# A change to a kernel

A Trainium2 kernel in Tile for eight cores. Each change is traced through the code before it is run; then its result is given, and at the end why.

## The inputs

From the reference program:

~~~python
kernel_name = 'mk_adj_resnorm_d4_adj_r2_2de0ff'
~~~

The reference program's inputs, by name, type and shape, before any split over the cores:

~~~text
x: bfloat16 [8, 1024, 128]
adj: bfloat16 [1024, 1024]
L0_gnn_W: bfloat16 [128, 128]
L0_gnn_b_lin: bfloat16 [128]
L0_gnn_b: bfloat16 [128]
L1_gnn_W1: bfloat16 [128, 256]
L1_gnn_W2: bfloat16 [256, 512]
L1_gnn_W3: bfloat16 [512, 128]
L2_gnn_W1: bfloat16 [256, 128]
L2_gnn_b1: bfloat16 [256]
L2_gnn_g1: bfloat16 [256]
L2_gnn_be1: bfloat16 [256]
L2_gnn_W2: bfloat16 [128, 256]
L2_gnn_b2: bfloat16 [128]
L2_gnn_g2: bfloat16 [128]
L2_gnn_be2: bfloat16 [128]
L3_gnn_W: bfloat16 [128, 384]
~~~

## The kernel

This version passes the check below. Parts that the changes do not touch are left out, as marked.

~~~python
import numpy as np
import concourse.bass as bass
import concourse.tile as tile
from concourse import mybir
BF = mybir.dt.bfloat16
F = mybir.dt.float32
U32 = mybir.dt.uint32
AF = mybir.ActivationFunctionType
ALU = mybir.AluOpType
AX = mybir.AxisListType
ET = mybir.EngineType
EPS = 1e-5
GROUPS = [list(range(8))]
SAFE = 24414.0 / 2
SHIFT = 25.0
LO, HI = 4.0e-36, 2.0e37
def input_shard_spec():
    return {"x": (("core_a", "core_b", "hbm"), None, None)}
def kernel(tc, ins, outs):
    with tc.manual_schedule(engines={ET.PE, ET.Activation, ET.DVE, ET.Pool, ET.SP}):
        body(tc, ins, outs)
def body(tc, ins, outs):
    nc = tc.nc
    out = outs[0]
    PE, ACT, DVE, POOL = nc.tensor, nc.scalar, nc.vector, nc.gpsimd
    PSUM = bass.MemoryType.PSUM
    pid = POOL.partition_id()
    def mm(o, l, r, start, stop, skip=False):
        return PE.matmul(o, l, r, start=start, stop=stop, skip_group_check=skip)
    def sl(c, w=512):
        return slice(c * w, c * w + w)
    with tc.tile_pool(name="cst", bufs=1) as cst:
        sbg = tc.tile_pool(name="sb0", bufs=1, side="right")
        sb = sbg.__enter__()
        ACT.preload_act_table_set("natural_log_exp_and_others")
        ident = cst.tile([128, 128], BF, name="ident")
        DVE.memset(ident[:], 1.0)
        POOL.affine_select(out=ident[:], in_=ident[:], compare_op=ALU.is_equal, fill=0.0, base=0,
                           pattern=[[-1, 128]], channel_multiplier=1)
        onesf = cst.tile([128, 1], F, name="onesf")
        DVE.memset(onesf[:], 1.0)
        minus = cst.tile([128, 1], F, name="minus")
        DVE.memset(minus[:], -1.0)
        lbias = cst.tile([128, 1], F, name="lbias")
        DVE.memset(lbias[:], -SHIFT)
        nident = cst.tile([128, 128], BF, name="nident")
        POOL.tensor_scalar(nident[:], ident[:], -2.0 ** 60, 0.0, ALU.mult, ALU.add)
        ones = cst.tile([128, 128], BF, name="ones")
        DVE.memset(ones[:], 1.0)
        epst = cst.tile([128, 1], F, name="epst")
        DVE.memset(epst[:], EPS)
        xn = cst.tile([128, 8, 128], BF, name="xn")
        xv = ins["x"][0].rearrange("(p t) c -> p t c", t=8)
        nc.sync.dma_start(out=xn[:, 0:4, :], in_=xv[:, 0:4, :])
        nc.scalar.dma_start(out=xn[:, 4:8, :], in_=xv[:, 4:8, :])
        W0 = cst.tile([128, 128], BF, name="W0")
        nc.scalar.dma_start(out=W0[:], in_=ins["L0_gnn_W"][:, :])
        def col(name, key, k, eng):
            t = cst.tile([128, k], BF, name=name)
            eng.dma_start(out=t[:], in_=ins[key].rearrange("(k p) -> p k", p=128))
            return t
        Aall = cst.tile([128, 8, 1024], BF, name="Aall")
        A = [Aall[:, t, :] for t in range(8)]
# ... lines 64 to 68 left out
        brow = cst.tile([128, 2, 128], BF, name="brow")
        nc.scalar.dma_start(out=brow[:, 0, :], in_=ins["L0_gnn_b_lin"].rearrange("(o c) -> o c", o=1).broadcast_to([128, 128]))
        nc.scalar.dma_start(out=brow[:, 1, :], in_=ins["L0_gnn_b"].rearrange("(o c) -> o c", o=1).broadcast_to([128, 128]))
        W1 = cst.tile([128, 256], BF, name="W1")
        nc.sync.dma_start(out=W1[:], in_=ins["L1_gnn_W1"][:, :])
        W2 = cst.tile([128, 2, 512], BF, name="W2")
        nc.sync.dma_start(out=W2[:], in_=ins["L1_gnn_W2"].rearrange("(k p) h -> p k h", p=128))
        W3 = cst.tile([128, 4, 128], BF, name="W3")
        nc.sync.dma_start(out=W3[:], in_=ins["L1_gnn_W3"].rearrange("(k p) h -> p k h", p=128))
        B1 = cst.tile([128, 2, 128], BF, name="B1")
        nc.sync.dma_start(out=B1[:], in_=ins["L2_gnn_W1"].rearrange("(k p) h -> p k h", p=128))
        B2 = cst.tile([128, 256], BF, name="B2")
        nc.sync.dma_start(out=B2[:], in_=ins["L2_gnn_W2"][:, :])
        WQ = cst.tile([128, 384], BF, name="WQ")
# ... lines 83 to 87 left out
        ATall = cst.tile([128, 8, 1024], BF, name="ATall")
        AT = [ATall[:, m, :] for m in range(8)]
        x1 = cst.tile([128, 8, 128], BF, name="x1")
        x2 = cst.tile([128, 8, 128], BF, name="x2")
        xs = cst.tile([128, 8, 128], BF, name="xs")
        x3 = cst.tile([128, 8, 128], BF, name="x3")
        qT = cst.tile([128, 1024], BF, name="qT")
        kT = cst.tile([128, 1024], BF, name="kT")
        va = cst.tile([128, 8, 4, 33], BF, name="va")
        DVE.memset(va[:, :, :, 32:33], 1.0)
        ha = cst.tile([128, 8, 129], BF, name="ha")
        DVE.memset(ha[:, :, 128:129], 1.0)
        def w8():
            return sb.tile([128, 1024], BF, name="w8", bufs=16)
        def gather(dst, src, name):
            with tc.collective(replica_groups=GROUPS, shared_outs=[dst], sems=1, stream=name) as cc:
                (recv,) = cc.sems
                cc.remote_dma_broadcast_einops(dst, src, remote_sem=recv, repeat="R p f -> S p R f")
                cc.wait_inc(recv, 16, acquire=[dst])
        class LN:
            def __init__(self, T):
                self.T = T
                self.st = sb.tile([128, T, 6], F, name="ln_st", bufs=3)
                self.mv = sb.tile([128, T, 2], F, name="ln_mv", bufs=6)
                self.rs = sb.tile([128, T], F, name="ln_rs", bufs=3)
                self.nm = None
            def stats(self, t, z):
                DVE.bn_stats(self.st[:, t, :], z)
            def aggr(self):
                for t in range(self.T):
                    DVE.bn_aggr(self.mv[:, t, :], self.st[:, t, :])
            def rstd(self, aggr=True):
                if aggr:
                    self.aggr()
                ACT.activation(self.rs[:], self.mv[:, :, 1], AF.Ln, bias=epst[:])
                ACT.activation(self.rs[:], self.rs[:], AF.Exp, scale=-0.5)
            def act_bias(self):
                self.nm = sb.tile([128, self.T], F, name="ln_nm", bufs=3)
                DVE.scalar_tensor_tensor(self.nm[:], self.mv[:, :, 0], -1.0, self.rs[:], ALU.mult, ALU.mult)
            def apply(self, t, z, res, eng):
                if eng is ACT:
                    ACT.activation(res, z, AF.Identity, bias=self.nm[:, t:t + 1], scale=self.rs[:, t:t + 1])
                else:
                    eng.tensor_scalar(res, z, self.mv[:, t, 0:1], self.rs[:, t:t + 1], ALU.subtract, ALU.mult)
        with tc.tile_pool(name="ps", bufs=1, space=PSUM) as ps:
            count = [0]
            def bk(i, shape=(512,), dt=F):
                count[0] += 1
                return ps.tile([128, *shape], dt, name=f"bk{count[0]}", offset=2048 * i)
            def pair(i):
                return [bk(i)[:], bk(i + 1)[:]]
            def warm(n, i):
                p = bk(i, (128,))
                for _ in range(n):
                    mm(p[:], ones[:], ones[:], True, True)
            warm(19, 7)
            xT = sb.tile([128, 8, 128], BF, name="xT")
            hT = sb.tile([128, 8, 128], BF, name="hT")
            hTn = hT[:].rearrange("d t p -> d p t")
            pb = [bk(c, (1024,), BF) for c in range(2)]
            for c in range(2):
                for j in range(4):
                    PE.transpose(pb[c][:, sl(j, 128)], xn[:, 4 * c + j, :], ident[:])
            xTf = xT[:].rearrange("c t p -> c (t p)")
            DVE.tensor_scalar(xTf[:, sl(0)].bitcast(U32), pb[0][:, sl(0)].bitcast(U32), 0, None, ALU.bitwise_or)
            ACT.copy(xTf[:, sl(1)], pb[1][:, sl(0)])
            hTf = hT[:].rearrange("c t p -> c (t p)")
            for c in range(2):
                p = bk(2 + c)
                mm(p[:], W0[:], xTf[:, sl(c)], True, True)
                if c == 0:
                    DVE.tensor_scalar(hTf[:, sl(c)], p[:], blin[:], None, ALU.add)
                else:
                    ACT.activation(hTf[:, sl(c)], p[:], AF.Identity, bias=blin[:])
            for c in range(2):
                p = bk(c)
                for j in range(4):
                    t = 4 * c + j
                    mm(p[:, sl(j, 128)], xT[:, t, :], W0[:], True, True)
                ACT.copy(ha[:, 4 * c:4 * c + 4, 0:128], p[:].rearrange("p (t c) -> p t c", c=128))
            bsum = sb.tile([128, 128], F, name="bsum")
            xb = sb.tile([128, 8, 128], F, name="xb")
            w0 = sb.tile([128, 8, 128], F, name="w0")
            z0 = sb.tile([128, 8, 128], F, name="z")
            Mk = sb.tile([128, 8, 1024], BF, name="Mk")
            hsq = sb.tile([128, 8, 128], F, name="hsq")
            dtmp = sb.tile([128, 8, 128], BF, name="dtmp")
            dA = sb.tile([128, 8], F, name="dA")
            fl = sb.tile([128, 8], F, name="fl")
            loff = sb.tile([128, 8], F, name="loff")
            lsum = sb.tile([128, 8], F, name="lsum")
            rin = sb.tile([128, 8], F, name="rin")
            s1 = sb.tile([128, 8], F, name="s1")
            s2 = sb.tile([128, 8], F, name="s2")
            for c in range(2):
                POOL.tensor_tensor(hsq[:, 4 * c:4 * c + 4, :], hT[:, 4 * c:4 * c + 4, :], hT[:, 4 * c:4 * c + 4, :], ALU.mult)
            def turn_adj(t, eng):
                p = bk(4 + t % 2, (8, 128), BF)
                for m in range(8):
                    PE.transpose(p[:, m, :], A[t][:, m::8], ident[:])
                d = ATall[:, :, sl(t, 128)]
                if eng is ACT:
                    ACT.copy(d, p[:])
                else:
                    DVE.tensor_scalar(d.bitcast(U32), p[:].bitcast(U32), 0, None, ALU.bitwise_or)
            def l0_limit(t, eng):
                eng.tensor_scalar(Mk[:, :, sl(t, 128)], ATall[:, :, sl(t, 128)], 2.0 ** 127, 0.0, ALU.mult, ALU.add)
            def l0_diag(ts):
                for t in ts:
                    POOL.tensor_tensor(dtmp[:, t, :], A[t][:, t::8], ident[:], ALU.mult)
            def l0_self(c):
                cs = slice(4 * c, 4 * c + 4)
                p = bk(7 if c == 0 else 4, (2, 4))
                for j in range(4):
                    mm(p[:, 0, j:j + 1], hsq[:, 4 * c + j, :], onesf[:], True, True)
                for j in range(4):
                    mm(p[:, 1, j:j + 1], dtmp[:, 4 * c + j, :], ones[:, 0:1], True, True)
                DVE.tensor_copy(dA[:, cs], p[:, 1, :])
                DVE.scalar_tensor_tensor(fl[:, cs], p[:, 0, :], -SHIFT, dA[:, cs], ALU.add, ALU.mult)
                ACT.activation(fl[:, cs], fl[:, cs], AF.Exp, scale=-1.0)
            units0 = [(0, 4, 2, m) for m in range(0, 8, 2)] + [(4, 2, 4, m) for m in (0, 4)] + [(6, 2, 4, m) for m in (0, 4)]
            E0, P0, O0 = {}, {}, {}
            def l0_first(n):
                t0, nt, mp, m0 = units0[n]
                w = 128 * nt
                S = bk(2 * (n % 2), (mp, w))
                for i in range(mp):
                    m = m0 + i
                    mine = t0 <= m < t0 + nt
                    bank = 512 // w
                    mm(S[:, i, :], hT[:, m, :], hTf[:, 128 * t0:128 * t0 + w], i % bank == 0, not mine, skip=True)
                    if mine:
                        mm(S[:, i, sl(m - t0, 128)], nident[:], ident[:], False, True, skip=True)
                E0[n] = w8()[:].rearrange("p (i w) -> p i w", i=mp)
                ACT.activation(E0[n], S[:], AF.Exp, bias=lbias[:])
            def l0_mask(n):
                t0, nt, mp, m0 = units0[n]
                w = 128 * nt
                P0[n] = w8()[:].rearrange("p (i w) -> p i w", i=mp)
                DVE.tensor_tensor(P0[n], E0[n], Mk[:, m0:m0 + mp, 128 * t0:128 * t0 + w], ALU.min)
            def l0_second(n):
                t0, nt, mp, m0 = units0[n]
                if m0 == 0:
                    O0[t0] = bk(6, (770,)) if t0 == 0 else bk(4 if t0 == 4 else 5, (258,))
                o = O0[t0]
                for i in range(mp):
                    for j in range(nt):
                        f = 512 * (j // 2) + 129 * (j % 2)
                        mm(o[:, f:f + 129], P0[n][:, i, sl(j, 128)], ha[:, m0 + i, :], m0 + i == 0 and j % 2 == 0, m0 + i == 7, skip=True)
            lns = [LN(4), LN(2), LN(2)]
            def l0_out(t0):
                l = lns[(0, 0, 1, 2)[t0 // 2]]
                nt = l.T
                cs = slice(t0, t0 + nt)
                o = O0[t0]
                for g in range(nt // 2):
                    DVE.tensor_copy(loff[:, t0 + 2 * g:t0 + 2 * g + 2], o[:, 512 * g + 128:512 * g + 258:129])
                DVE.tensor_tensor(lsum[:, cs], loff[:, cs], fl[:, cs], ALU.mult)
                DVE.tensor_tensor(lsum[:, cs], lsum[:, cs], dA[:, cs], ALU.add)
                DVE.reciprocal(rin[:, cs], lsum[:, cs])
                DVE.tensor_tensor(s2[:, cs], rin[:, cs], dA[:, cs], ALU.mult)
                DVE.tensor_tensor(s1[:, cs], rin[:, cs], fl[:, cs], ALU.mult)
                for j in range(nt):
                    DVE.scalar_tensor_tensor(w0[:, t0 + j, :], ha[:, t0 + j, 0:128], s2[:, t0 + j:t0 + j + 1], xb[:, t0 + j, :], ALU.mult, ALU.add)
                yield
                for j in range(nt):
                    f = 512 * (j // 2) + 129 * (j % 2)
                    DVE.scalar_tensor_tensor(z0[:, t0 + j, :], o[:, f:f + 128], s1[:, t0 + j:t0 + j + 1], w0[:, t0 + j, :], ALU.mult, ALU.add)
                    l.stats(j, z0[:, t0 + j, :])
                    if j == 1:
                        yield
                l.rstd()
                if t0 == 0:
                    for j in range(4):
                        l.apply(j, z0[:, j, :], x1[:, j, :], POOL)
                else:
                    l.act_bias()
                    l.apply(0, z0[:, t0, :], x1[:, t0, :], DVE)
                    l.apply(1, z0[:, t0 + 1, :], x1[:, t0 + 1, :], ACT)
            POOL.tensor_tensor(bsum[:], brow[:, 0, :], brow[:, 1, :], ALU.add)
            l0_diag(range(4))
            turn_adj(0, DVE)
            turn_adj(1, ACT)
            l0_limit(0, DVE)
            turn_adj(2, DVE)
            l0_limit(1, POOL)
            l0_first(0)
            turn_adj(3, DVE)
            l0_limit(2, DVE)
            l0_limit(3, DVE)
            for t in range(4):
                POOL.tensor_tensor(xb[:, t, :], xn[:, t, :], bsum[:], ALU.add)
            l0_diag(range(4, 8))
            l0_first(1)
            l0_self(0)
            l0_mask(0)
            def late(t):
                turn_adj(t, DVE)
                l0_limit(t, POOL)
            steps = {2: [lambda: late(4)], 3: [lambda: late(5)], 4: [lambda: late(6)],
                     5: [lambda: late(7), lambda: l0_self(1), lambda: [
                         POOL.tensor_tensor(xb[:, t, :], xn[:, t, :], bsum[:], ALU.add) for t in range(4, 8)]]}
            todo = []
            for i in range(2, 12):
                if i < 8:
                    l0_first(i)
                for step in steps.get(i, ()):
                    step()
                if i < 9:
                    l0_mask(i - 1)
                if i == 9:
                    p2 = pair(6)
                    for m in range(4):
                        for c in range(2):
                            mm(p2[c], x1[:, m, :], AT[m][:, sl(c)], m == 0, False)
                if 0 <= i - 2 < 8:
                    l0_second(i - 2)
                if todo:
                    if next(todo[0], "end") == "end":
                        todo.pop(0)
                if i - 2 in (3, 5, 7):
                    todo.append(l0_out({3: 0, 5: 4, 7: 6}[i - 2]))
            for g in todo:
                for _ in g:
                    pass
            junk = sb.tile([128, 1024], BF, name="junk")
            dsum = sb.tile([128, 8], F, name="dsum")
            both = [sb.tile([128, 1024], F, name="both", bufs=3) for t in range(8)]
            def degrees(ts, eng):
                for t in ts:
                    if eng is ACT:
                        ACT.activation(junk[:], both[t][:], AF.Identity, accum_out=dsum[:, t:t + 1])
                    else:
                        DVE.reduce_sum(dsum[:, t:t + 1], both[t][:], axis=AX.X)
            B1T = cst.tile([128, 256], BF, name="B1T")
            B2T = cst.tile([128, 2, 128], BF, name="B2T")
            def contract(p, lhs, rhs, m0=0):
                for m in range(m0, 6):
                    for c in range(2):
                        mm(p[c], lhs(m), rhs[m][:, sl(c)], m == 0, False)
                for c in range(2):
                    for m in (6, 7):
                        mm(p[c], lhs(m), rhs[m][:, sl(c)], False, m == 7)
            gT = w8()
            contract(p2, lambda m: x1[:, m, :], AT, 4)
            pw = bk(4, (1024,), BF)
            for k in range(2):
                PE.transpose(pw[:, sl(k, 128)], B1[:, k, :], ident[:])
                PE.transpose(pw[:, sl(2 + k, 128)], B2[:, sl(k, 128)], ident[:])
            bd = sb.tile([128, 2, 128], BF, name="bd")
            POOL.memset(bd[:], 0.0)
            for h in range(4):
                POOL.memset(bd[32 * h:32 * h + 32, :, sl(h, 32)], 1.0)
            pg = bk(5, (2, 128))
            for k in range(2):
                mm(pg[:, k, :], WQ[:, sl(k, 128)], WQ[:, sl(k, 128)], True, True)
            ACT.copy(gT[:, sl(0)], p2[0])
            DVE.tensor_copy(gT[:, sl(1)], p2[1])
            G = sb.tile([128, 2, 128], BF, name="G")
            DVE.tensor_tensor(G[:], pg[:], bd[:], ALU.mult)
            h1 = sb.tile([128, 8, 256], BF, name="h1")
            for k in range(4):
# ... lines 350 to 354 left out
                if k % 2 == 0:
                    ACT.activation(o, pk[:], AF.Relu)
                else:
                    DVE.tensor_scalar(o, pk[:], 0.0, None, ALU.max)
            ACT.copy(B1T[:], pw[:, 0:256])
            ACT.copy(B2T[:], pw[:, 256:512].rearrange("p (k c) -> p k c", c=128))
            g2T = [w8() for k in range(2)]
            pg = bk(5, (2, 128))
            for k in range(2):
                mm(pg[:, k, :], G[:, k, :], G[:, 1 - k, :], True, True)
            GG = sb.tile([128, 2, 128], BF, name="GG")
            ACT.copy(GG[:], pg[:])
            X = sb.tile([128, 128], F, name="X")
            tr = sb.tile([128, 1], F, name="tr")
            trb = sb.tile([128, 3], BF, name="trb")
            pts = sb.tile([128, 3], F, name="pts")
            ok = sb.tile([128, 8], F, name="ok")
            chk = sb.tile([128, 1024], BF, name="chk")
            cnt = sb.tile([128, 1], F, name="cnt")
            cnts = sb.tile([128, 8], F, name="cnts")
            cnt1 = sb.tile([128, 1], F, name="cnt1")
            redoi = sb.tile([128, 1], mybir.dt.int32, name="redoi")
            mine = Aall[:, bass.ds(pid, 1), :].rearrange("p o m -> p (o m)")
            POOL.tensor_scalar(chk[:], mine, 0.0, 1.0, ALU.is_equal, ALU.mult)
            POOL.tensor_tensor(chk[:], chk[:], mine, ALU.add)
            ACT.activation(chk[:], chk[:], AF.Square, bias=minus[:], accum_out=cnt[:])
            gather(cnts[:].rearrange("p (r o) -> p r o", o=1), cnt[:], "chk")
            for t in range(8):
                POOL.tensor_tensor(both[t][:], A[t], AT[t], ALU.add)
            def flags():
                DVE.reduce_sum(cnt1[:], cnts[:], axis=AX.X)
                DVE.tensor_scalar(ok[:], loff[:], HI, None, ALU.is_le)
                DVE.scalar_tensor_tensor(ok[:], lsum[:], LO, ok[:], ALU.is_ge, ALU.mult)
                for l, t in zip(lns, (0, 4, 6)):
                    o = ok[:, t:t + l.T]
                    DVE.scalar_tensor_tensor(o, l.mv[:, :, 1], 1.0e30, o, ALU.is_le, ALU.mult)
                DVE.reduce_sum(bad[:], ok[:], axis=AX.X)
                DVE.tensor_scalar(bad[:], bad[:], -1.0, 8.0, ALU.mult, ALU.add)
                DVE.tensor_tensor(trb[:, 1:2], bad[:], cnt1[:], ALU.add)
                DVE.tensor_copy(trb[:, 2:3], cnt1[:])
            good = sb.tile([128, 1], F, name="good")
            bad = sb.tile([128, 1], F, name="bad")
            badi = sb.tile([128, 1], mybir.dt.int32, name="badi")
            WQs = cst.tile([128, 128], BF, name="WQs")
            for k in range(2):
                pg = pair(6 - 2 * k)
                contract(pg, lambda m: h1[:, m, sl(k, 128)], AT)
                if k == 0:
                    px = bk(0, (2, 128))
                    for i in range(2):
                        mm(px[:, i, :], GG[:, 1 - i, :], GG[:, i, :], True, True)
                    ACT.copy(X[:], px[:, 0, :])
                if k == 1:
                    flags()
                if k == 0:
                    DVE.tensor_tensor(X[:], X[:], px[:, 1, :], ALU.mult)
                    DVE.reduce_sum(tr[:], X[:], axis=AX.X)
                    DVE.tensor_copy(trb[:, 0:1], tr[:])
                else:
                    pt = bk(3, (3,))
                    mm(pt[:], ones[:], trb[:], True, True)
                ACT.copy(g2T[k][:, sl(0)], pg[0])
                DVE.tensor_copy(g2T[k][:, sl(1)], pg[1])
            h2T = [w8() for k in range(4)]
            pq = {}
            def w2(q, k):
                for c in range(2):
                    mm(pq[q][c], W2[:, k, sl(q, 128)], g2T[k][:, sl(c)], k == 0, k == 1)
            def relu2(q):
                ACT.activation(h2T[q][:, sl(0)], pq[q][0], AF.Relu)
                DVE.tensor_scalar(h2T[q][:, sl(1)], pq[q][1], 0.0, None, ALU.max)
            pq[0] = pair(0)
            w2(0, 0)
            DVE.tensor_copy(pts[:], pt[:])
            pq[1] = pair(2)
            w2(1, 0)
            w2(0, 1)
            relu2(0)
            degrees((0, 1), ACT)
            w2(1, 1)
            relu2(1)
            degrees((2, 3), DVE)
            DVE.tensor_scalar(good[:], pts[:, 2:3], 0.0, None, ALU.is_equal)
            DVE.scalar_tensor_tensor(good[:], pts[:, 0:1], SAFE, good[:], ALU.is_lt, ALU.mult)
            DVE.tensor_scalar(redoi[:], pts[:, 1:2], 0.0, None, ALU.not_equal)
            DVE.tensor_scalar(bad[:], good[:], -1.0, 1.0, ALU.mult, ALU.add)
            DVE.tensor_copy(badi[:], bad[:])
            DVE.tensor_scalar(WQs[:], WQ[:, 0:128], good[:], None, ALU.mult)
            DVE.tensor_scalar(bad[:], bad[:], 2.0 ** 100, None, ALU.mult)
            DVE.tensor_scalar(va[:, :, :, 32:33], va[:, :, :, 32:33], bad[:], None, ALU.add)
            pq[2] = pair(4)
            w2(2, 0)
            w2(2, 1)
            relu2(2)
            degrees((4,), DVE)
            degrees((5,), ACT)
            pq[3] = pair(6)
            w2(3, 0)
            w2(3, 1)
            relu2(3)
            degrees((6,), DVE)
            degrees((7,), ACT)
            s3 = sb.tile([128, 8, 128], BF, name="s3")
            for c in range(2):
                p = bk(c)
                for q in range(4):
                    for j in range(4):
                        mm(p[:, sl(j, 128)], h2T[q][:, sl(4 * c + j, 128)], W3[:, q, :], q == 0 and j == 0, q == 3, skip=True)
                (ACT.copy if c == 0 else DVE.tensor_copy)(s3[:, 4 * c:4 * c + 4, :].rearrange("p t c -> p (t c)"), p[:])
            deg = sb.tile([128, 8], F, name="deg")
            DVE.scalar_tensor_tensor(deg[:], dsum[:], 1.0, dA[:], ALU.add, ALU.subtract)
            dinv = cst.tile([128, 8], F, name="dinv")
            ACT.activation(dinv[:], deg[:], AF.Ln)
            ACT.activation(dinv[:], dinv[:], AF.Exp, scale=-0.5)
            dhi = sb.tile([128, 8], BF, name="dhi")
            dlo = sb.tile([128, 8], F, name="dlo")
            DVE.tensor_copy(dhi[:], dinv[:])
            DVE.tensor_tensor(dlo[:], dinv[:], dhi[:], ALU.subtract)
            dd = sb.tile([128, 2, 1024], BF, name="dd")
            for t in range(8):
                POOL.tensor_scalar(dd[:, 0, sl(t, 128)], ident[:], dinv[:, t:t + 1], 0.0, ALU.mult, ALU.add)
                POOL.tensor_scalar(dd[:, 1, sl(t, 128)], ident[:], dlo[:, t:t + 1], 0.0, ALU.mult, ALU.add)
            pz = [bk(2 + i, (256,)) for i in range(4)]
            za = [pz[t // 2][:, sl(t % 2, 128)] for t in range(8)]
            for t in range(8):
                mm(za[t], ident[:], x1[:, t, :], t % 2 == 0, False, skip=True)
            for ts, ms in ((range(4), range(4)), (range(4), range(4, 8)), (range(4, 8), range(8))):
                for t in ts:
                    for m in ms:
                        mm(za[t], AT[m][:, sl(t, 128)], s3[:, m, :], False, m == 7, skip=True)
            rd = sb.tile([128, 8], F, name="rd")
            nmd = sb.tile([128, 8], F, name="nmd")
            ls = [LN(4), LN(4)]
            def l1_norm():
                for c in range(2):
# ... lines 490 to 493 left out
                    l.rstd()
                    DVE.tensor_tensor(rd[:, cs], l.rs[:], dinv[:, cs], ALU.mult)
                    DVE.scalar_tensor_tensor(nmd[:, cs], l.mv[:, :, 0], -1.0, rd[:, cs], ALU.mult, ALU.mult)
                    for j in range(2):
                        t = 4 * c + j
                        DVE.tensor_scalar(xs[:, t, :], za[t], l.mv[:, j, 0:1], rd[:, t:t + 1], ALU.subtract, ALU.mult)
                        t += 2
                        ACT.activation(xs[:, t, :], za[t], AF.Identity, bias=nmd[:, t:t + 1], scale=rd[:, t:t + 1])
            redo_flag = nc.values_load(redoi[0:1, 0:1], min_val=0, max_val=1)
            l1_norm()
            def redo():
                sq = Mk
                DVE.tensor_tensor(sq[:], ATall[:], ATall[:], ALU.mult)
                qt = sb.tile([128, 128], BF, name="redo_q")
                sm = sb.tile([128, 16], F, name="redo_s")
                zt = sb.tile([128, 128], F, name="redo_z")
                ex, ext = [sb.tile([128, 1024], BF, name=f"redo{i}") for i in range(2)]
                big = sb.tile([128, 1024], F, name="T", bufs=2)
                with tc.For_i(0, 8, 1) as t:
                    ACT.copy(qt[:], hT[:, bass.ds(t, 1), :].rearrange("d o p -> d (o p)"))
                    S = bk(0, (1024,))
                    for c in range(2):
                        mm(S[:, sl(c)].rearrange("d (p t) -> d p t", t=8), qt[:], hTn[:, sl(c, 64), :], True, True)
                    DVE.tensor_tensor(big[:], S[:], Aall[:, bass.ds(t, 1), :].rearrange("p o m -> p (o m)"), ALU.mult)
                    DVE.tensor_scalar(junk[:], big[:], 0.0, None, ALU.is_equal)
                    DVE.scalar_tensor_tensor(big[:], junk[:], -1.0e16, big[:], ALU.mult, ALU.add)
                    DVE.reduce_max(sm[:, 0:1], big[:], axis=AX.X)
                    DVE.tensor_scalar(sm[:, 1:2], sm[:, 0:1], -1.0, None, ALU.mult)
                    ACT.activation(ex[:], big[:], AF.Exp, bias=sm[:, 1:2])
                    p = bk(6, (1024,), BF)
                    for m in range(8):
                        PE.transpose(p[:, sl(m, 128)], ex[:, m::8], ident[:])
                    ACT.copy(ext[:], p[:])
                    o = bk(7, (129,))
                    for m in range(8):
                        mm(o[:], ext[:, sl(m, 128)], ha[:, m, :], m == 0, m == 7)
                    DVE.reciprocal(sm[:, 2:3], o[:, 128:129])
                    DVE.scalar_tensor_tensor(zt[:], o[:, 0:128], sm[:, 2:3], xb[:, bass.ds(t, 1), :].rearrange("p o c -> p (o c)"), ALU.mult, ALU.add)
                    DVE.bn_stats(sm[:, 4:10], zt[:])
                    DVE.bn_aggr(sm[:, 10:12], sm[:, 4:10])
                    ACT.activation(sm[:, 12:13], sm[:, 11:12], AF.Ln, bias=epst[:])
                    ACT.activation(sm[:, 12:13], sm[:, 12:13], AF.Exp, scale=-0.5)
                    DVE.tensor_scalar(x1[:, bass.ds(t, 1), :].rearrange("p o c -> p (o c)"), zt[:], sm[:, 10:11], sm[:, 12:13], ALU.subtract, ALU.mult)
                S2 = [sq[:, m, :] for m in range(8)]
                p = pair(6)
                contract(p, lambda m: x1[:, m, :], S2)
                for c in range(2):
                    DVE.tensor_copy(gT[:, sl(c)], p[c])
                for k in range(4):
                    p = bk(k % 2)
                    for j in range(2):
                        mm(p[:, sl(j, 256)], gT[:, sl(2 * k + j, 128)], W1[:], True, True)
                    DVE.tensor_scalar(h1[:, 2 * k:2 * k + 2, :].rearrange("p t c -> p (t c)"), p[:], 0.0, None, ALU.max)
                for k in range(2):
                    p = pair(6 * k)
                    contract(p, lambda m: h1[:, m, sl(k, 128)], S2)
                    for c in range(2):
                        DVE.tensor_copy(g2T[k][:, sl(c)], p[c])
                for q in range(4):
                    p = pair(6 * (q % 2))
                    for c in range(2):
                        for k in range(2):
                            mm(p[c], W2[:, k, sl(q, 128)], g2T[k][:, sl(c)], k == 0, k == 1)
                        DVE.tensor_scalar(h2T[q][:, sl(c)], p[c], 0.0, None, ALU.max)
                for c in range(2):
                    p = bk(c)
                    for q in range(4):
                        for j in range(4):
                            mm(p[:, sl(j, 128)], h2T[q][:, sl(4 * c + j, 128)], W3[:, q, :], q == 0 and j == 0, q == 3, skip=True)
                    DVE.tensor_copy(s3[:, 4 * c:4 * c + 4, :].rearrange("p t c -> p (t c)"), p[:])
                for t in range(8):
                    mm(za[t], ident[:], x1[:, t, :], t % 2 == 0, False, skip=True)
                for t in range(8):
                    for m in range(8):
                        mm(za[t], S2[m][:, sl(t, 128)], s3[:, m, :], False, m == 7, skip=True)
                l1_norm()
            with tc.If(redo_flag == 1):
                redo()
            def x2_apply(c, engines):
                ls[c].act_bias()
                for j, e in enumerate(engines):
                    ls[c].apply(j, za[4 * c + j], x2[:, 4 * c + j, :], e)
            x2_apply(0, (DVE, DVE, ACT, ACT))
            agc = w8()
            af = sb.tile([128, 1024], F, name="T", bufs=2)
            ref = sb.tile([128, 1], F, name="ref")
            nref = sb.tile([128, 1], F, name="nref")
            rhl = sb.tile([128, 2], BF, name="rhl")
            dB = sb.tile([128, 1024], F, name="T", bufs=2)
            p2 = pair(0)
            for m in range(4):
                for c in range(2):
                    mm(p2[c], xs[:, m, :], AT[m][:, sl(c)], m == 0, False, skip=True)
            for h in range(2):
                p = bk(6 + h)
                for s in range(2):
                    mm(p[:], ones[:], dd[:, s, sl(h)], s == 0, s == 1)
                ACT.copy(dB[:, sl(h)], p[:])
            for c in range(2):
                for m in range(4, 8):
                    mm(p2[c], xs[:, m, :], AT[m][:, sl(c)], False, False, skip=True)
                for j in range(4):
                    mm(p2[c][:, sl(j, 128)], xs[:, 4 * c + j, :], ident[:], False, j == 3, skip=True)
# ... lines 597 to 615 left out
            wr = sb.tile([128, 2], F, name="wr")
            def batch_stats(tiles, K, tag, shift=None):
                st = sb.tile([128, K, 3], F, name=f"bst{tag}")
                DVE.memset(st[:, :, 0:1], 1.0)
                raw = sb.tile([128, K, 2, 6], F, name=f"braw{tag}")
# ... lines 621 to 629 left out
                al = sb.tile([128, 8, K * 3], F, name=f"ball{tag}")
                gather(al[:], st[:].rearrange("p k s -> p (k s)"), "bn" + tag)
                mv = sb.tile([128, K, 2], F, name=f"bmv{tag}")
                for k in range(K):
                    DVE.bn_aggr(mv[:, k, :], al[:, :, 3 * k:3 * k + 3])
                rs = sb.tile([128, K], F, name=f"brs{tag}")
# ... lines 636 to 639 left out
            sc = sb.tile([128, 2], F, name="sc")
            tb = sb.tile([128, 2], F, name="tb")
# ... lines 642 to 659 left out
            sc2 = sb.tile([128, 1], F, name="sc2")
            tb2 = sb.tile([128, 1], F, name="tb2")
            flag = nc.values_load(badi[0:1, 0:1], min_val=0, max_val=1)
            nm2 = sb.tile([128, 1], F, name="nm2")
# ... lines 664 to 676 left out
            for j in range(4):
                ls[1].stats(j, za[4 + j])
            def x3_apply(c, j, eng):
                ls[c].apply(j, za[4 * c + j], x3[:, 4 * c + j, :], eng)
            ls[0].act_bias()
# ... lines 682 to 686 left out
            def turn_x3(c, i):
                p = bk(i, (1024,), BF)
                for j in range(4):
                    PE.transpose(p[:, sl(j, 128)], x3[:, 4 * c + j, :], ident[:])
                DVE.tensor_scalar(x3T[:, sl(c)].bitcast(U32), p[:, sl(0)].bitcast(U32), 0, None, ALU.bitwise_or)
            def proj(c, i, w, dst, copy):
                p = bk(i)
                mm(p[:], w[:], x3T[:, sl(c)], True, True)
                copy(dst[:, sl(c)], p[:])
            def proj_v(c, i):
                p = bk(i)
                for j in range(4):
                    t = 4 * c + j
                    mm(p[:, sl(j, 128)], x3T[:, sl(t, 128)], WQ[:, 256:384], True, True)
                DVE.tensor_copy(va[:, 4 * c:4 * c + 4, :, 0:32], p[:].rearrange("p (t h d) -> p t h d", t=4, h=4))
# ... lines 702 to 709 left out
            SCALE = float(1.0 / np.sqrt(32.0))
            ov = out.rearrange("b (p t) c -> p b t c", t=8)
            fin = cst.tile([128, 8, 128], BF, name="fin")
# ... lines 713 to 716 left out
            def first(n):
                t0, nt, mp, hp2, m0 = units[n]
                w = 128 * nt
                cols = slice(128 * t0, 128 * t0 + w)
                S = bk(2 * (n % 3), (2, mp, w))
                for i in range(mp):
                    for h in range(2):
                        r = 32 * (2 * hp2 + h)
                        mm(S[:, h, i, :], kT[r:r + 32, sl(m0 + i, 128)], qT[r:r + 32, cols], True, True)
                E = w8()[:].rearrange("p (h i w) -> p h i w", h=2, i=mp)
                ACT.activation(E, S[:], AF.Exp, scale=SCALE)
                Et[n] = E
            def mask(n):
                t0, nt, mp, hp2, m0 = units[n]
                w = 128 * nt
                cols = slice(128 * t0, 128 * t0 + w)
                E = Et[n]
                P = Pt[n] = w8()[:].rearrange("p (h i w) -> p h i w", h=2, i=mp)
                mk = ATall[:, m0:m0 + mp, cols]
                DVE.tensor_tensor(P, E, mk[:, None].broadcast_to([128, 2, mp, w]), ALU.mult)
            def second(n):
                t0, nt, mp, hp2, m0 = units[n]
                P = Pt[n]
                if m0 == 0:
                    acs[t0, hp2] = bk(6 + hp2, (4, 2, 33))
                    if hp2 == 0:
                        z3s[t0] = sb.tile([128, nt, 128], F, name=f"z3_{t0}")
# ... lines 744 to 750 left out
            def finish(t0, nt, hp2):
# ... lines 752 to 754 left out
                ri = sb.tile([128, 4, 2], F, name="ri", bufs=2)
# ... lines 756 to 774 left out
                ev = cst.tile([128, 8, 128 * nt], BF, name=f"ev{t0}")
# ... lines 776 to 778 left out
            x3r = sb.tile([128, 8, 128], F, name="z")
            POOL.tensor_copy(x3r[:], x3[:])
            def careful():
                def wide(i):
                    return sb.tile([128, 1024], BF, name=("P", "PT")[i % 2], bufs=2)
                xc, qc, kc, vc = wide(0), wide(1), wide(0), wide(1)
                pc, tcm = [sb.tile([128, 1024], BF, name=f"careful{i}") for i in range(2)]
                miss = junk
                qt = sb.tile([128, 128], BF, name="careful_q")
                small = sb.tile([128, 4], F, name="careful_s")
                big = sb.tile([128, 1024], F, name="T", bufs=2)
# ... lines 790 to 804 left out
                with tc.For_i(0, 8, 1) as t:
                    DVE.tensor_scalar(miss[:], Aall[:, bass.ds(t, 1), :].rearrange("p o m -> p (o m)"), 0.0, None, ALU.is_equal)
                    ACT.copy(qt[:], qc[:, bass.ds(t * 128, 128)])
                    for h in range(4):
                        r = slice(32 * h, 32 * h + 32)
                        S = bk(4, (1024,))
# ... lines 811 to 860 left out
~~~

## The check

Each version is built for the chip and then run in the instruction-level simulator with its race detector on. The run must end, and the outputs must be finite and agree with the reference within bounds. A version can fail by a data race, a semaphore race, a deadlock, NaN or inf, wrong values, a read of memory that it has not written, or a refusal by the build. The simulator fills memory that was never written with NaN and refuses most reads of bytes that still belong to an earlier tile. Tile gives a tile its slot at its first write; tiles of one tag take their slots in the order in which the code first writes them, while other ready work may be reordered; a deadlock over slots is found when the kernel is built. The race detector takes semaphore waits and drains, with what follows from them, as order. Queue order serves between TensorE's matmuls and transposes, except in the row-tile case below; on another engine it does not order a compute instruction's write after an earlier compute instruction's read, whatever the distance. It also counts as data races, when nothing orders them, two engines on one PSUM bank and 32-partition quadrant, reads included; two matmuls from different row tiles of one tiling mode into one bank and quadrant; and two Pool instructions in which different Q7 cores both read or both write the same 16 partitions, the cores being counted from each operand's start partition. A wait on an engine's compute instruction covers its earlier compute instructions. Most reads of SBUF or PSUM bytes last written under another tensor's name are refused, padding included.

## Change 1, to the kernel above

~~~diff
--- before.py
+++ after.py
@@ -152,19 +152,20 @@
             DVE.tensor_scalar(xTf[:, sl(0)].bitcast(U32), pb[0][:, sl(0)].bitcast(U32), 0, None, ALU.bitwise_or)
             ACT.copy(xTf[:, sl(1)], pb[1][:, sl(0)])
             hTf = hT[:].rearrange("c t p -> c (t p)")
-            for c in range(2):
+            def hx(c):
                 p = bk(2 + c)
                 mm(p[:], W0[:], xTf[:, sl(c)], True, True)
                 if c == 0:
                     DVE.tensor_scalar(hTf[:, sl(c)], p[:], blin[:], None, ALU.add)
                 else:
                     ACT.activation(hTf[:, sl(c)], p[:], AF.Identity, bias=blin[:])
-            for c in range(2):
-                p = bk(c)
-                for j in range(4):
-                    t = 4 * c + j
-                    mm(p[:, sl(j, 128)], xT[:, t, :], W0[:], True, True)
-                ACT.copy(ha[:, 4 * c:4 * c + 4, 0:128], p[:].rearrange("p (t c) -> p t c", c=128))
+            def hnat():
+                for c in range(2):
+                    p = bk(6 + c)
+                    for j in range(4):
+                        t = 4 * c + j
+                        mm(p[:, sl(j, 128)], xT[:, t, :], W0[:], True, True)
+                    ACT.copy(ha[:, 4 * c:4 * c + 4, 0:128], p[:].rearrange("p (t c) -> p t c", c=128))
             bsum = sb.tile([128, 128], F, name="bsum")
             xb = sb.tile([128, 8, 128], F, name="xb")
             w0 = sb.tile([128, 8, 128], F, name="w0")
@@ -179,12 +180,17 @@
             rin = sb.tile([128, 8], F, name="rin")
             s1 = sb.tile([128, 8], F, name="s1")
             s2 = sb.tile([128, 8], F, name="s2")
-            for c in range(2):
+            def l0_square(c):
                 POOL.tensor_tensor(hsq[:, 4 * c:4 * c + 4, :], hT[:, 4 * c:4 * c + 4, :], hT[:, 4 * c:4 * c + 4, :], ALU.mult)
+            turned = {}
             def turn_adj(t, eng):
-                p = bk(4 + t % 2, (8, 128), BF)
+                p = turned[t] = bk(4 + t % 2, (8, 128), BF)
                 for m in range(8):
                     PE.transpose(p[:, m, :], A[t][:, m::8], ident[:])
+                if eng is not None:
+                    evac(t, eng)
+            def evac(t, eng):
+                p = turned[t]
                 d = ATall[:, :, sl(t, 128)]
                 if eng is ACT:
                     ACT.copy(d, p[:])
@@ -202,6 +208,7 @@
                     mm(p[:, 0, j:j + 1], hsq[:, 4 * c + j, :], onesf[:], True, True)
                 for j in range(4):
                     mm(p[:, 1, j:j + 1], dtmp[:, 4 * c + j, :], ones[:, 0:1], True, True)
+                yield
                 DVE.tensor_copy(dA[:, cs], p[:, 1, :])
                 DVE.scalar_tensor_tensor(fl[:, cs], p[:, 0, :], -SHIFT, dA[:, cs], ALU.add, ALU.mult)
                 ACT.activation(fl[:, cs], fl[:, cs], AF.Exp, scale=-1.0)
@@ -247,6 +254,7 @@
                 DVE.reciprocal(rin[:, cs], lsum[:, cs])
                 DVE.tensor_tensor(s2[:, cs], rin[:, cs], dA[:, cs], ALU.mult)
                 DVE.tensor_tensor(s1[:, cs], rin[:, cs], fl[:, cs], ALU.mult)
+                yield
                 for j in range(nt):
                     DVE.scalar_tensor_tensor(w0[:, t0 + j, :], ha[:, t0 + j, 0:128], s2[:, t0 + j:t0 + j + 1], xb[:, t0 + j, :], ALU.mult, ALU.add)
                 yield
@@ -258,37 +266,49 @@
                         yield
                 l.rstd()
                 if t0 == 0:
+                    l.act_bias()
                     for j in range(4):
-                        l.apply(j, z0[:, j, :], x1[:, j, :], POOL)
+                        l.apply(j, z0[:, j, :], x1[:, j, :], (POOL, ACT)[j % 2])
                 else:
                     l.act_bias()
                     l.apply(0, z0[:, t0, :], x1[:, t0, :], DVE)
                     l.apply(1, z0[:, t0 + 1, :], x1[:, t0 + 1, :], ACT)
+            def xbias(ts):
+                for t in ts:
+                    POOL.tensor_tensor(xb[:, t, :], xn[:, t, :], bsum[:], ALU.add)
             POOL.tensor_tensor(bsum[:], brow[:, 0, :], brow[:, 1, :], ALU.add)
-            l0_diag(range(4))
-            turn_adj(0, DVE)
-            turn_adj(1, ACT)
-            l0_limit(0, DVE)
+            selfs = [l0_self(0), l0_self(1)]
+            turn_adj(0, None)
+            l0_diag((0,))
+            hx(0)
+            turn_adj(1, None)
+            hx(1)
+            evac(0, DVE)
+            xbias(range(2))
+            l0_diag((1, 2))
+            l0_first(0)
+            l0_square(0)
+            evac(1, ACT)
+            l0_limit(0, POOL)
             turn_adj(2, DVE)
-            l0_limit(1, POOL)
-            l0_first(0)
+            l0_first(1)
             turn_adj(3, DVE)
             l0_limit(2, DVE)
             l0_limit(3, DVE)
-            for t in range(4):
-                POOL.tensor_tensor(xb[:, t, :], xn[:, t, :], bsum[:], ALU.add)
-            l0_diag(range(4, 8))
-            l0_first(1)
-            l0_self(0)
+            l0_limit(1, POOL)
+            hnat()
+            l0_diag((3,))
+            next(selfs[0])
             l0_mask(0)
-            def late(t):
-                turn_adj(t, DVE)
-                l0_limit(t, POOL)
-            steps = {2: [lambda: late(4)], 3: [lambda: late(5)], 4: [lambda: late(6)],
-                     5: [lambda: late(7), lambda: l0_self(1), lambda: [
-                         POOL.tensor_tensor(xb[:, t, :], xn[:, t, :], bsum[:], ALU.add) for t in range(4, 8)]]}
+            l0_square(1)
+            steps = {2: [lambda: turn_adj(4, ACT), lambda: l0_limit(4, POOL)],
+                     3: [lambda: turn_adj(5, DVE), lambda: l0_limit(5, POOL), lambda: next(selfs[0], 0)],
+                     4: [lambda: turn_adj(6, ACT), lambda: l0_limit(6, POOL), lambda: xbias((2, 3))],
+                     5: [lambda: turn_adj(7, DVE), lambda: l0_limit(7, POOL),
+                         lambda: l0_diag(range(4, 8)), lambda: next(selfs[1]), lambda: xbias(range(4, 8))],
+                     7: [lambda: next(selfs[1], 0)]}
             todo = []
-            for i in range(2, 12):
+            for i in range(2, 11):
                 if i < 8:
                     l0_first(i)
                 for step in steps.get(i, ()):
@@ -300,25 +320,24 @@
                     for m in range(4):
                         for c in range(2):
                             mm(p2[c], x1[:, m, :], AT[m][:, sl(c)], m == 0, False)
-                if 0 <= i - 2 < 8:
+                if i < 10:
                     l0_second(i - 2)
                 if todo:
                     if next(todo[0], "end") == "end":
                         todo.pop(0)
                 if i - 2 in (3, 5, 7):
                     todo.append(l0_out({3: 0, 5: 4, 7: 6}[i - 2]))
+            pdeg = bk(3, (8,))
+            for t in range(8):
+                for m in range(8):
+                    mm(pdeg[:, t:t + 1], AT[m][:, sl(t, 128)], ones[:, 0:1], t == 0 and m == 0, False, skip=True)
+                    mm(pdeg[:, t:t + 1], A[m][:, t::8], ones[:, 0:1], False, m == 7, skip=True)
+            deg = sb.tile([128, 8], F, name="deg")
             for g in todo:
                 for _ in g:
                     pass
+            DVE.tensor_tensor(deg[:], pdeg[:], dA[:], ALU.subtract)
             junk = sb.tile([128, 1024], BF, name="junk")
-            dsum = sb.tile([128, 8], F, name="dsum")
-            both = [sb.tile([128, 1024], F, name="both", bufs=3) for t in range(8)]
-            def degrees(ts, eng):
-                for t in ts:
-                    if eng is ACT:
-                        ACT.activation(junk[:], both[t][:], AF.Identity, accum_out=dsum[:, t:t + 1])
-                    else:
-                        DVE.reduce_sum(dsum[:, t:t + 1], both[t][:], axis=AX.X)
             B1T = cst.tile([128, 256], BF, name="B1T")
             B2T = cst.tile([128, 2, 128], BF, name="B2T")
             def contract(p, lhs, rhs, m0=0):
@@ -379,8 +398,6 @@
             POOL.tensor_tensor(chk[:], chk[:], mine, ALU.add)
             ACT.activation(chk[:], chk[:], AF.Square, bias=minus[:], accum_out=cnt[:])
             gather(cnts[:].rearrange("p (r o) -> p r o", o=1), cnt[:], "chk")
-            for t in range(8):
-                POOL.tensor_tensor(both[t][:], A[t], AT[t], ALU.add)
             def flags():
                 DVE.reduce_sum(cnt1[:], cnts[:], axis=AX.X)
                 DVE.tensor_scalar(ok[:], loff[:], HI, None, ALU.is_le)
@@ -430,10 +447,8 @@
             w2(1, 0)
             w2(0, 1)
             relu2(0)
-            degrees((0, 1), ACT)
             w2(1, 1)
             relu2(1)
-            degrees((2, 3), DVE)
             DVE.tensor_scalar(good[:], pts[:, 2:3], 0.0, None, ALU.is_equal)
             DVE.scalar_tensor_tensor(good[:], pts[:, 0:1], SAFE, good[:], ALU.is_lt, ALU.mult)
             DVE.tensor_scalar(redoi[:], pts[:, 1:2], 0.0, None, ALU.not_equal)
@@ -446,14 +461,10 @@
             w2(2, 0)
             w2(2, 1)
             relu2(2)
-            degrees((4,), DVE)
-            degrees((5,), ACT)
             pq[3] = pair(6)
             w2(3, 0)
             w2(3, 1)
             relu2(3)
-            degrees((6,), DVE)
-            degrees((7,), ACT)
             s3 = sb.tile([128, 8, 128], BF, name="s3")
             for c in range(2):
                 p = bk(c)
@@ -461,10 +472,8 @@
                     for j in range(4):
                         mm(p[:, sl(j, 128)], h2T[q][:, sl(4 * c + j, 128)], W3[:, q, :], q == 0 and j == 0, q == 3, skip=True)
                 (ACT.copy if c == 0 else DVE.tensor_copy)(s3[:, 4 * c:4 * c + 4, :].rearrange("p t c -> p (t c)"), p[:])
-            deg = sb.tile([128, 8], F, name="deg")
-            DVE.scalar_tensor_tensor(deg[:], dsum[:], 1.0, dA[:], ALU.add, ALU.subtract)
             dinv = cst.tile([128, 8], F, name="dinv")
-            ACT.activation(dinv[:], deg[:], AF.Ln)
+            ACT.activation(dinv[:], deg[:], AF.Ln, bias=onesf[:])
             ACT.activation(dinv[:], dinv[:], AF.Exp, scale=-0.5)
             dhi = sb.tile([128, 8], BF, name="dhi")
             dlo = sb.tile([128, 8], F, name="dlo")
~~~

### Trace

1. Hunks in order.
 - `hx(c)` and `hnat()` become functions; the `ha` projection moves from banks 0, 1 to `bk(6 + c)`, banks 6, 7.
 - `l0_square(c)` wraps the Pool squares; `turn_adj` splits into transposes and `evac` (banks 4, 5).
 - `l0_self` gains a `yield` between its matmuls and its reads (bank 7 for c=0, bank 4 for c=1).
 - `l0_out` gains one `yield` after `s1`; `x1` tiles 0 to 3 alternate POOL and ACT, with `act_bias`.
 - The prologue is reordered; `steps` is rewritten; the loop runs `range(2, 11)`; `if i < 10` guards `l0_second`.
 - `pdeg = bk(3, (8,))` and a new `deg` from matmuls replace `both`, `dsum` and `degrees`.
 - The `Ln` for `dinv` takes `bias=onesf[:]`.

2. Prologue banks. `pb` sits in banks 0, 1 and is copied out before `hx`. `hx(0)` and `hx(1)` use banks 2 and 3, with DVE and ACT evacuating. `l0_first(0)` takes `bk(0, (2, 512))`, banks 0-1, and `l0_first(1)` banks 2-3. Each older tile's last reader is earlier in every involved queue, so nothing can loop. `hnat` takes 6 and 7; the `warm` tile in bank 7 has no later access. `l0_first(0)` needs all of `hTf` columns 0:512 and `hT` for m = 0, 1, produced by `hx(0)`. These close.

3. Prologue operands. `l0_square(0)` follows `hx(0)`; `l0_diag((0,))`, `((1, 2))`, `((3,))` cover `dtmp` 0 to 3 before `next(selfs[0])`. `l0_limit` for 0 to 3 precedes `l0_mask(0)`. `evac(0, DVE)` writes `ATall` before `l0_limit(0, POOL)`, and `turned[t]` is set before each `evac`. Each read has an earlier writer.

4. Question: is bank 7 free when `l0_second(0)` needs it? `next(selfs[0])` creates `bk(7, (2, 4))`, bytes 14336 to 14368, writes it on TensorE and stops at the yield. Its DVE reads, `DVE.tensor_copy(dA[:, cs], p[:, 1, :])` and the `fl` line, come only at the second `next`, the last lambda of `steps[3]`. At i=2, `l0_second(0)` has m0 = 0 and t0 = 0, so `O0[t0] = bk(6, (770,))`: 3080 bytes from 12288 to 15368. That covers bank 7, including the 32 bytes above. The first of its j=2 matmuls writes f = 512, exactly the start of bank 7. The new tile cannot have its bytes until the self tile's last readers finish, and those stand at i=3.

5. Does that merely delay TensorE, or does it loop? TensorE order: i=2: `l0_first(2)`, transposes of `turn_adj(4, ACT)`, `l0_second(0)`; i=3: `l0_first(3)`, transposes of `turn_adj(5, DVE)`. DVE order: i=2: `l0_mask(1)`; i=3: the evacuation of turn 5, then (after the Pool limit) the two self reads, then `l0_mask(2)`. So:
 - `l0_second(0)` waits for the DVE self reads, for bank 7;
 - those reads stand behind the DVE evacuation of turn 5 in the same queue;
 - that evacuation waits for the turn 5 transposes;
 - those stand behind `l0_second(0)` on TensorE.
 This is a cycle. `tc.manual_schedule(engines={ET.PE, ... ET.DVE, ...})` names both engines, so their written order is read as kept. The original ran all of `l0_self(0)` before the loop, so bank 7 was read out before `O0[0]`.

6. The same split for c=1. `next(selfs[1])` at i=5 writes `bk(4, (2, 4))`; its reads come at i=7. `l0_second(4)` at i=6 takes `bk(4, (258,))` and must wait. DVE between: `l0_mask(5)` and the first part of `l0_out(0)`, needing `E0[5]` and `O0[0]` from i=5 or earlier; then at i=7 the self reads come first. None needs TensorE work after `l0_second(4)`, so this one only stalls and would resolve.

7. Question: is `x1` written before `p2` reads it at i=9? `l0_out(0)` is appended at i=5, after that trip's `next`. It now has three yields. Trips: i=6 stops after `s1`; i=7 stops after `w0`; i=8 does z0 for j=0, 1 and stops; i=9 does j=2, 3, `rstd` and the `x1` applies. At i=9 the unchanged `mm(p2[c], x1[:, m, :], AT[m][:, sl(c)], m == 0, False)` for m = 0 to 3 comes before that `next`. Before the change two yields ended the generator at i=8. So `p2` is traced reading `x1` tiles 0 to 3 with no earlier writer; the later applies become writes after a read. That is a second fault: memory never written, filled with NaN in the simulator.

8. Does `p2 = pair(6)` itself loop at i=9? It waits for `O0[0]`, last read by DVE for j=2, 3 at i=9. Those DVE operations need `w0` and `s1`, not `p2`, so no cycle forms there. The fault of step 7 would then show as a read of unwritten `x1`.

9. `pdeg`. `bk(3, (8,))` follows `l0_first(7)`, whose S spans banks 2-3 and is read by an ACT exponential at i=7; ACT needs nothing later for it. One start flag at t=0, m=0 clears bank 3's bits across all quadrants, and the other seven columns overwrite first and add afterwards: the Trainium skill's PSUM page describes exactly that per-column rule. Each column sums `AT[m][:, sl(t, 128)]` and `A[m][:, t::8]` over 128 partitions and 8 m, that is row sum plus column sum, the former `both` reduction. Then `deg` subtracts `dA`, and the `Ln` bias of 1 restores the added one. The bias `onesf` is a float32 `[128, 1]`, legal for ScalarE. Sound.

10. Remaining. The alternation of POOL and ACT in `l0_out(0)` has `nm` from `act_bias` first. Removing `both` shrinks the pool by 12 KiB per partition. `junk` remains for `redo` and `careful`. `l1_norm`, `redo` and `careful` are partly left out and carry no weight here.

11. Weighing. Two faults stand: the slot cycle over bank 7 between `l0_second(0)` and the delayed self reads, and the `p2` read of `x1` ahead of its writers. The cycle sits at i=2 to 3 and is found when the kernel is built; the unwritten read sits at i=9 and needs a run to reach. The Trainium skill does not say how a builder treats an untouched tile that is read, which leaves some weight on that outcome. The forecast is a deadlock first.

Verdict before the run: it deadlocks (chance of passing: 3 in 100).

### Result

The version deadlocked.

~~~text
concourse.bass_interp.DeadlockException: Deadlock detected!
Tile bk17_344 (needed by I-345, InstMatmult from kernel.py::29) is waiting for a slot of tag 'offset=12288 bytes=4096 bufs=1 align_bytes=32' of pool 'ps' (bufs=1); live tiles on the bytes of that tag's free slots: bk14_314.
If tiles on the same bytes must be live at the same time, give one of them other bytes, for example with offset= or a larger ring window.
Core 0, ins I-346, InstMatmult from kernel.py::29 deadlocked waiting for instruction I-345, InstMatmult from kernel.py::29 to start in instruction I-346
Core 0, ins I-347, InstMatmult from kernel.py::29 deadlocked waiting for instruction I-346, InstMatmult from kernel.py::29 to start in instruction I-347
~~~

## Trying a fix

Step 5 found this: bk17_344 is `O0[0]`, 4096 bytes at 12288, and bk14_314 is the tile of `l0_self(0)` in bank 7, whose reads stand at i=3. They move to i=2, before `l0_second(0)`. Step 7's early `p2` read moves to i=10.

~~~diff
--- before.py
+++ after.py
@@ -302,6 +302,6 @@
             l0_mask(0)
             l0_square(1)
-            steps = {2: [lambda: turn_adj(4, ACT), lambda: l0_limit(4, POOL)],
-                     3: [lambda: turn_adj(5, DVE), lambda: l0_limit(5, POOL), lambda: next(selfs[0], 0)],
+            steps = {2: [lambda: turn_adj(4, ACT), lambda: l0_limit(4, POOL), lambda: next(selfs[0], 0)],
+                     3: [lambda: turn_adj(5, DVE), lambda: l0_limit(5, POOL)],
                      4: [lambda: turn_adj(6, ACT), lambda: l0_limit(6, POOL), lambda: xbias((2, 3))],
                      5: [lambda: turn_adj(7, DVE), lambda: l0_limit(7, POOL),
@@ -316,5 +316,5 @@
                 if i < 9:
                     l0_mask(i - 1)
-                if i == 9:
+                if i == 10:
                     p2 = pair(6)
                     for m in range(4):
~~~

The self reads need only prologue matmuls, so bank 7 frees before `O0[0]`. `l0_out(0)` is resumed at i=6, 7, 8 and 9; its fourth resume writes `x1` 0 to 3, and `p2` at i=10 follows both those writes and the last `O0[0]` reads. The c=1 split only stalls. Both `pdeg` sums match the old ones. Left-out uses of bank 3 or of `dsum` remain a small risk. Chance of passing: 85 in 100.

The patched version passed the check.

The run confirms that the patched version builds and passes; it was not run on a chip, and neither hunk was tested alone. The patch cures the bank 7 cycle. It gives up the overlap of the c=0 self reads with trip 3 and starts `p2` one trip later. The c=1 wait at i=6 to 7 stays; resuming `selfs[1]` in a step at i=6 would put its reads ahead of `l0_second(4)` in the code.

## Why change 1 failed

The deciding rule comes from the build's message: a tile waits for its slot while another tile is live on its bytes. `tc.manual_schedule` keeps the written order of the queues, which closes the cycle. Before change 1, `l0_self(0)` ran whole ahead of the loop. For `p2` the rule is that a read sees only what the code wrote before it; with two yields, `l0_out(0)` had ended in time.

On a chip. The build stops while the instructions are being ordered, so no program exists and nothing reaches a chip.

The trace in hindsight. The forecast was right, by the true cause: step 5 decided it, on the byte ranges of step 4, and both hold. One detail of step 10 is false: `redo` is printed whole, while `l1_norm` and `careful` have lines left out; the forecast does not rest on it.

Step 5's premise that the written order "is read as kept" was an assumption; the results agree with it. Step 7's second fault stands in the printed code but was never run by itself: the build stopped ahead of it, and the patched version moves the read. Step 6's reading of c=1 is borne out, since the patched version keeps that split and passes.

To carry over. When a `yield` postpones the reads of a PSUM tile under a manual schedule, find the next tile on the same bytes, padding included. Then check that neither the postponed reads nor any instruction queued ahead of them needs, directly or through another engine, work queued behind that tile's first write. Count the resumes of each generator too: one more `yield` can push its writes past a reader.
